# A change to a kernel

A Trainium2 kernel in raw Bass for eight cores. Each change is traced through the code before it is run; then its result is given, and at the end why.

## The inputs

From the reference program:

~~~python
kernel_name = 'mk_recurrent_d1_jaxref_4096_5c5c5e'
def setup_inputs(seed: int = 0):
    np.random.seed(seed)
    _w = jnp.asarray
    def _L0_attn_setup():
        import jax, jax.numpy as jnp
        import numpy as np
        BLOCK_H = 32
        BLOCK_W = 32
        N_FEAT = 4096
        K_FEAT = 4096
        key = jax.random.key(seed)
        k1, k2, k3 = jax.random.split(key, 3)
        data = jax.random.normal(k1, (4, 1024, K_FEAT), dtype=jnp.float32)
        weight = jax.random.normal(k2, (N_FEAT, K_FEAT), dtype=jnp.float32) * 0.02
        nb, kb = (N_FEAT // BLOCK_H, K_FEAT // BLOCK_W)
        block_pattern = jax.random.randint(k3, (nb, kb), 0, 2, dtype=jnp.int32)
        mask = jnp.repeat(jnp.repeat(block_pattern, BLOCK_H, axis=0), BLOCK_W, axis=1)
        return {'data': data, 'weight': weight, 'mask': mask}
    _L0_attn_in = _L0_attn_setup()
    def _L0_ffn_setup():
        import jax, jax.numpy as jnp
        import numpy as np
        HIDDEN = 4096
        INTER = 11008
        B, S = (2, 1024)
        key = jax.random.key(seed)
        ks = jax.random.split(key, 7)
        x = jax.random.normal(ks[0], (B, S, HIDDEN), dtype=jnp.float32)
        w_gate = jax.random.randint(ks[1], (INTER, HIDDEN), -127, 128, dtype=jnp.int32)
        w_up = jax.random.randint(ks[2], (INTER, HIDDEN), -127, 128, dtype=jnp.int32)
        w_down = jax.random.randint(ks[3], (HIDDEN, INTER), -127, 128, dtype=jnp.int32)
        s_gate = jax.random.uniform(ks[4], (INTER,), dtype=jnp.float32) * 0.02 + 0.001
        s_up = jax.random.uniform(ks[5], (INTER,), dtype=jnp.float32) * 0.02 + 0.001
        s_down = jax.random.uniform(ks[6], (HIDDEN,), dtype=jnp.float32) * 0.02 + 0.001
        return {'x': x, 'w_gate': w_gate, 's_gate': s_gate, 'w_up': w_up, 's_up': s_up, 'w_down': w_down, 's_down': s_down}
    _L0_ffn_in = _L0_ffn_setup()
    _d = {
        "L0_attn_data": _L0_attn_in["data"],
        "L0_attn_weight": _L0_attn_in["weight"],
        "L0_attn_mask": _L0_attn_in["mask"],
        "L0_ffn_w_gate": _L0_ffn_in["w_gate"],
        "L0_ffn_s_gate": _L0_ffn_in["s_gate"],
        "L0_ffn_w_up": _L0_ffn_in["w_up"],
        "L0_ffn_s_up": _L0_ffn_in["s_up"],
        "L0_ffn_w_down": _L0_ffn_in["w_down"],
        "L0_ffn_s_down": _L0_ffn_in["s_down"],
    }
    _x0 = _d["L0_attn_data"]
    _d["L0_attn_data"] = jax.random.normal(jax.random.fold_in(jax.random.key(seed), 1), (4, 2048, 4096), dtype=_x0.dtype)
    del _x0
    return _d
~~~

## The kernel

This version passes the check below.

~~~python
import numpy as np
import ml_dtypes
from contextlib import ExitStack
import concourse.bass as bass
import concourse.mybir as mybir
from concourse.bass_utils import run_bass_kernel_spmd
F32 = mybir.dt.float32
F16 = mybir.dt.float16
BF16 = mybir.dt.bfloat16
I32 = mybir.dt.int32
AF = mybir.ActivationFunctionType
ALU = mybir.AluOpType
AX = mybir.AxisListType
NCORES = 8
T = 1024
D = 4096
NI = 11008
NPR = 43
EPS = 1e-5
NA, NC = 2 * NPR, 16
UC, UD = NA, NA + NC
KCH = (15, 14, 14)
KOF = (0, 15, 29)
NU = UD + 48
BANK = (0, 1, 2, 0, 1, 2, 3)
SPROD = (0, 1, 2, 5, 6)
SIN = ((0, 1, 1), (2, 3, 1), (2, 1, 1), (3, 1, -1), (0, 2, -1))
TTS = (0, 4, 1, 5, 2, 6, 3, 7)
def kind(n):
    if n < UC:
        return "u" if n % 2 else "g"
    return "c" if n < UD else "d"
def npass(n):
    return (n - UD) // 16
def nks(n):
    return KCH[npass(n)] if n >= UD else 16
def build_nc():
    nc = bass.Bass("TRN2", target_bir_lowering=False)
    din = lambda n, s, d: nc.dram_tensor(n, s, d, kind="ExternalInput").ap()
    d_x = din("x", [T, D], F32)
    d_xT = din("xT", [16, 128, 2048], F32)
    d_hwt = din("hwt", [16, 4, 128, 2048], F32)
    d_mask = din("mask", [D, D], I32)
    d_hwg = din("hwg", [NPR, 4, 128, 2048], I32)
    d_hwu = din("hwu", [NPR, 4, 128, 2048], I32)
    d_hwd = [din(f"hwd{c}", [16, 4, 128, KCH[c] * 128], I32) for c in range(3)]
    d_sg = din("sgc", [128, NA], F32)
    d_su = din("suc", [128, NA], F32)
    d_sd = din("sdc", [128, 32], F32)
    d_e32 = din("e32f", [128, D], BF16)
    d_gm4 = din("gmat4", [128, 4], F32)
    d_idn = din("identh", [128, 128], F16)
    d_out = nc.dram_tensor("outT", [16, 128, 2048], F32, kind="ExternalOutput").ap()
    d_h = nc.dram_tensor("hcd", [7, 128, NPR * 512], BF16, kind="Internal").ap()
    d_s = nc.dram_tensor("sTd", [16, 128, 2048], BF16, kind="Internal").ap()
    d_pt = nc.dram_tensor("ptd", [16, 128, 2048], F32, kind="Internal").ap()
    with ExitStack() as top:
        sem = lambda n: top.enter_context(nc.semaphore(n))
        sems = lambda n, k: [sem(f"{n}{i}") for i in range(k)]
        cst_ld = sems("cst_ld", 5)
        x_ld = sems("x_ld", 6)
        sqv, rst, agg, nrm_a, nrm_p = sem("sqv"), sem("rst"), sem("agg"), sem("nrm_a"), sem("nrm_p")
        bns, rcp = sem("bns"), sem("rcp")
        ptr, xcp, xcmb = sem("ptr"), sem("xcp"), sem("xcmb")
        w_ld = sems("w_ld", 8)
        s_ok, prod, cp = sem("s_ok"), sem("prod"), sem("cp")
        q1, r1, q2, r2 = sem("q1"), sem("r1"), sem("q2"), sem("r2")
        t11, o11, t22, o22 = sem("t11"), sem("o11"), sem("t22"), sem("o22")
        sil_ok, hs, cmb, hc_st = sem("sil_ok"), sem("hs"), sem("cmb"), sem("hc_st")
        mk_ld = sems("mk_ld", 2)
        mred, mmm, mth, mex, mcp, e32_ld = (sem("mred"), sem("mmm"), sem("mth"), sem("mex"),
                                            sem("mcp"), sem("e32_ld"))
        wt_ld = sems("wt_ld", 3)
        wm, cc, s_st = sem("wm"), sem("cc"), sem("s_st")
        hx_ld = sems("hx_ld", 7)
        dcp, d21, d12 = sem("dcp"), sem("d21"), sem("d12")
        o_st = sems("o_st", 2)
        pt_ld, st_ld, xt_ld = sem("pt_ld"), sem("st_ld"), sem("xt_ld")
        gsl, fmul, fadd = sem("gsl"), sem("fmul"), sem("fadd")
        base = (nc.sbuf_base + 63) // 64 * 64
        at = lambda n, s, d, o: nc.alloc_sbuf_tensor_at(n, s, d, offset=base + o)
        K = 1024
        X = [at(f"X{i}", [128, 8192], F16, 16 * K * i) for i in range(7)]
        H = [at(f"H{i}", [128, 8192], BF16, 16 * K * i) for i in range(7)]
        f0 = 112 * K
        raw = [at(f"raw{i}", [128, 2048], BF16, f0 + 4 * K * i) for i in range(4)]
        f0 += 16 * K
        sg_c = at("sg_c", [128, NA], F32, f0)
        su_c = at("su_c", [128, NA], F32, f0 + 352)
        sd_c = at("sd_c", [128, 32], F32, f0 + 704)
        gm4 = at("gm4", [128, 4], F32, f0 + 832)
        idn = at("idn", [128, 128], F16, f0 + 864)
        bmf = at("bmf", [128, 128], BF16, f0 + 1120)
        red = [at(f"red{i}", [128, 128], F32, f0 + 1376 + 512 * i) for i in range(2)]
        bst = [at(f"bst{i}", [128, 48], F32, f0 + 2400 + 192 * i) for i in range(2)]
        mv = at("mv", [128, 16], F32, f0 + 2784)
        sqt = at("sqt", [128, 8], F32, f0 + 2848)
        rstd = at("rstd", [128, 8], F32, f0 + 2880)
        nmr = at("nmr", [128, 8], F32, f0 + 2912)
        epsc = at("epsc", [128, 1], F32, f0 + 2944)
        u0 = f0 + 3 * K
        xs = [at(f"xs{i}", [128, D], F32, u0 + o * K) for i, o in enumerate((16, 32, 0))]
        xn = [at(f"xn{i}", [128, D], F16, u0 + (48 + 8 * i) * K) for i in range(2)]
        tm12 = at("tm12", [128, 2048], F16, u0 + 64 * K)
        tm21 = at("tm21", [128, 2048], F16, u0 + 68 * K)
        S = [at(f"S{i}", [128, 2048], BF16, u0 + 4 * K * i) for i in range(4)]
        raw += [at(f"raw{4 + i}", [128, 2048], BF16, u0 + (16 + 4 * i) * K) for i in range(4)]
        m2, m5, m1 = [at(n, [128, 512], F32, u0 + o * K) for n, o in (("m2", 32), ("m5", 34), ("m1", 36))]
        C11 = at("C11", [128, 512], F32, u0 + 38 * K)
        C22 = at("C22", [128, 512], F32, u0 + 40 * K)
        st = at("st", [128, 2048], BF16, u0 + 38 * K)
        mk = [at(f"mk{i}", [128, 1024], I32, u0 + (42 + 4 * i) * K) for i in range(2)]
        e32 = at("e32", [128, D], BF16, u0 + 42 * K)
        me = at("me", [128, 4096], BF16, u0 + 50 * K)
        sil = at("sil", [128, 2048], F32, u0 + 58 * K)
        hc = at("hc", [128, 7 * 512], BF16, u0 + 66 * K)
        hb = at("hb", [128, 1024], BF16, u0 + 73 * K)
        wts = [at(f"wts{i}", [128, 2048], F32, u0 + o * K) for i, o in enumerate((42, 58, 66))]
        ot = [at(f"ot{i}", [128, 2048], F32, u0 + o * K) for i, o in enumerate((42, 58))]
        pt = at("pt", [128, 2048], F32, u0 + 50 * K)
        xt = at("xt", [128, 2048], F32, u0 + 66 * K)
        bk = [nc.alloc_psum_tensor(f"bk{i}", [128, 512], F32) for i in range(8)]
        trb = [b.bitcast(F16) for b in bk]
        def bank(n, s):
            return bk[(4 * n + s) % 7]
        def slot(n, b):
            return (4 * n + b) % 8
        def w_cnt(n, b):
            return 16 * sum(1 for m in range(n % 2, n + 1, 2) if kind(m) != "c")
        def x4(t, j):
            return t[:, :].rearrange("p (k t) -> p k t", t=512)[:, :, j * 128:(j + 1) * 128]
        def k16(t):
            return t[:, :].rearrange("p (k t) -> p k t", t=128)
        WT_SLOT = [0] * 4 + [(i + 1) % 3 for i in range(60)]
        WT_USE = [sum(1 for j in range(i + 1) if WT_SLOT[j] == WT_SLOT[i]) for i in range(64)]
        WT_PREV = [max([j for j in range(i) if WT_SLOT[j] == WT_SLOT[i]], default=None) for i in range(64)]
        with nc.Block("all") as blk:
            @blk.sync
            def _(sy):
                def xload(tt):
                    for h in range(2):
                        if tt >= 3:
                            sy.wait_ge(nrm_p if h else nrm_a, tt - 2)
                        sy.dma_start(xs[tt % 3][:, h * 2048:(h + 1) * 2048],
                                     d_x[TTS[tt] * 128:(TTS[tt] + 1) * 128, h * 2048:(h + 1) * 2048]
                                     ).then_inc(x_ld[2 * (tt % 3) + h], 16)
                xload(0)
                for i, (t, d) in enumerate([(idn, d_idn), (sg_c, d_sg), (su_c, d_su), (sd_c, d_sd),
                                            (gm4, d_gm4)]):
                    sy.dma_start(t[:, :], d).then_inc(cst_ld[i], 16)
                for tt in range(1, 8):
                    xload(tt)
                sy.wait_ge(nrm_a, 8)
                sy.wait_ge(nrm_p, 8)
                sy.wait_ge(ptr, 32)
                for c in range(128):
                    if c >= 2:
                        sy.wait_ge(mred, c - 1)
                    sy.dma_start(mk[c % 2][:, :],
                                 d_mask[(c // 4) * 128:(c // 4 + 1) * 128, (c % 4) * 1024:(c % 4 + 1) * 1024]
                                 ).then_inc(mk_ld[c % 2], 16)
                sy.wait_ge(mred, 128)
                sy.dma_start(e32[:, :], d_e32).then_inc(e32_ld, 16)
                for i in range(64):
                    if i == 0:
                        sy.wait_ge(mex, 8)
                    elif WT_PREV[i] is not None:
                        sy.wait_ge(wm, WT_PREV[i] + 1)
                    else:
                        sy.wait_ge(hs, 4 * NPR)
                        sy.wait_ge(cmb, 5 * NPR)
                        sy.wait_ge(hc_st, 16 * NPR)
                    sy.dma_start(wts[WT_SLOT[i]][:, :], d_hwt[i // 4, i % 4]
                                 ).then_inc(wt_ld[WT_SLOT[i]], 16)
                sy.wait_ge(hc_st, 16 * NPR)
                def hload(c, i):
                    sy.wait_ge(prod, 7 * (UD + 16 * c - 1) + i + 1)
                    sy.dma_start(H[i][:, 0:KCH[c] * 512],
                                 d_h[i, :, KOF[c] * 512:(KOF[c] + KCH[c]) * 512]).then_inc(hx_ld[i], 16)
                def pload(n):
                    v = (n - UD) % 16
                    first = n == UD + 16
                    if first:
                        sy.wait_ge(wm, 64)
                    else:
                        sy.wait_ge(d12, n - UD - 16)
                        sy.wait_ge(r2, n - UD - 16)
                    p = n - 16
                    sy.wait_ge(o_st[p % 2], 16 * ((p - UD) // 2 + 1))
                    sy.dma_start(pt[:, :], d_pt[v]).then_inc(pt_ld, 16)
                def sxload(n):
                    v = (n - UD) % 16
                    if n == UD + 32:
                        sy.wait_ge(s_st, 16 * 16)
                        sy.wait_ge(wm, 64)
                    else:
                        sy.wait_ge(fadd, 2 * (n - UD - 32))
                    sy.dma_start(st[:, :], d_s[v]).then_inc(st_ld, 16)
                    sy.dma_start(xt[:, :], d_xT[v]).then_inc(xt_ld, 16)
                for i in range(7):
                    hload(0, i)
                for c in (1, 2):
                    for i in range(5):
                        hload(c, i)
                    pload(UD + 16 * c)
                    for i in (5, 6):
                        hload(c, i)
                    for v in range(16):
                        if c == 2:
                            sxload(UD + 32 + v)
                        if v < 15:
                            pload(UD + 16 * c + v + 1)
                for i in range(2):
                    sy.wait_ge(o_st[i], 16 * 24)
            @blk.gpsimd
            def _(gp):
                def wload(n):
                    for b in range(4):
                        if n in (0, 1):
                            if n == 1:
                                gp.wait_ge(nrm_a, 7)
                                gp.wait_ge(nrm_p, 7)
                        else:
                            m = n - 2
                            gp.wait_ge(s_ok, 5 * m + (5, 4, 5, 4)[b])
                            if b in (1, 2):
                                gp.wait_ge(prod, 7 * m + (0, 4, 5)[b])
                        k = nks(n) * 128
                        if kind(n) == "d":
                            src = d_hwd[npass(n)][(n - UD) % 16, b]
                        else:
                            src = (d_hwg if kind(n) == "g" else d_hwu)[n // 2, b]
                        gp.dma_start(raw[slot(n, b)][:, 0:k], src).then_inc(w_ld[slot(n, b)], 16)
                for tt in range(8):
                    gp.wait_ge(rcp, tt + 1)
                    gp.wait_ge(x_ld[2 * (tt % 3) + 1], 16 * (tt // 3 + 1))
                    if tt >= 2:
                        gp.wait_ge(ptr, 4 * (tt - 2) + 4)
                    gp.tensor_scalar(xn[tt % 2][:, 2048:], xs[tt % 3][:, 2048:], mv[:, 2 * tt:2 * tt + 1],
                                     rstd[:, tt:tt + 1], ALU.subtract, ALU.mult).then_inc(nrm_p, 1)
                    if tt == 5:
                        wload(0)
                for n in range(1, NU):
                    if kind(n) != "c":
                        wload(n)
            @blk.tensor
            def _(te):
                te.wait_ge(cst_ld[0], 16)
                for tt in range(8):
                    for k in range(4):
                        te.wait_ge(nrm_p if k >= 2 else nrm_a, tt + 1)
                        if tt >= 2:
                            te.wait_ge(xcp, 4 * (tt - 2) + k + 1)
                        for c in range(8):
                            ins = te.transpose(trb[4 * (tt % 2) + k][:, c * 128:(c + 1) * 128],
                                               xn[tt % 2][:, (8 * k + c) * 128:(8 * k + c + 1) * 128],
                                               idn[:, :])
                        ins.then_inc(ptr, 1)
                te.wait_ge(cst_ld[4], 16)
                for n in range(NU):
                    kd = kind(n)
                    nk = nks(n)
                    for i in range(7):
                        if i in SPROD:
                            o = 5 * n + SPROD.index(i)
                            te.wait_ge(s_ok, o + 1)
                            A = S[o % 4]
                        else:
                            b = 1 if i == 3 else 2
                            if kd == "c":
                                te.wait_ge(wm, 4 * (n - UC) + b + 1)
                            else:
                                te.wait_ge(w_ld[slot(n, b)], w_cnt(n, b))
                            A = raw[slot(n, b)]
                        if n == 0:
                            if i < 2:
                                te.wait_ge(xcp, (26, 32)[i])
                            else:
                                te.wait_ge(xcmb, 15 + (0, 0, 2, 1, 3, 5, 4)[i])
                        if kd == "d" and (n - UD) % 16 == 0:
                            te.wait_ge(hx_ld[i], 16 * (npass(n) + 1))
                        B = H[i] if kd == "d" else X[i]
                        s = BANK[i]
                        if i in (0, 1, 2, 6):
                            e = 4 * n + s - 7
                            if e >= 0:
                                te.wait_ge(o22 if e % 4 in (1, 3) else o11, e // 4 + 1)
                        else:
                            te.wait_ge(cp, 3 * n + i - 2)
                        for k in range(nk):
                            ins = te.matmul(bank(n, s)[:, :], A[:, k * 128:(k + 1) * 128],
                                            B[:, k * 512:(k + 1) * 512],
                                            start=(k == 0 and i in (0, 1, 2, 6)), stop=(k == nk - 1),
                                            skip_group_check=True)
                        ins.then_inc(prod, 1)
                        if i == 0 and n < 2 * 40:
                            pr = n // 2
                            if kd == "u" and pr < 32:
                                te.wait_ge(mred, 4 * pr + 4)
                                if pr >= 1:
                                    te.wait_ge(mth, pr)
                                te.matmul(bk[7][:, 0:4], red[pr % 2][:, :], gm4[:, :],
                                          start=True, stop=True).then_inc(mmm, 1)
                            if kd == "g" and pr >= 32:
                                e = pr - 32
                                te.wait_ge(e32_ld, 16)
                                te.wait_ge(mth, 32)
                                if e >= 1:
                                    te.wait_ge(mcp, e)
                                for k in range(4):
                                    kt = 4 * e + k
                                    ins = te.matmul(bk[7][:, k * 128:(k + 1) * 128],
                                                    e32[:, kt * 128:(kt + 1) * 128], bmf[:, :],
                                                    start=True, stop=True, skip_group_check=True)
                                ins.then_inc(mex, 1)
            @blk.scalar
            def _(sc):
                def copies(tt):
                    jp, th = tt // 2, tt % 2
                    j = TTS[tt] % 4
                    for k in range(4):
                        sc.wait_ge(ptr, 4 * tt + k + 1)
                        if th == 0:
                            dst = x4(X[0], j)[:, 8 * k:8 * k + 8, :] if k < 2 else k16(tm21)[:, 8 * k - 16:8 * k - 8, :]
                        else:
                            dst = k16(tm12)[:, 8 * k:8 * k + 8, :] if k < 2 else x4(X[1], j)[:, 8 * k - 16:8 * k - 8, :]
                        if jp >= 1 and (th == 0) == (k >= 2):
                            sc.wait_ge(xcmb, 5 * jp)
                        sc.activation(dst, trb[4 * th + k][:, :].rearrange("p (k t) -> p k t", t=128),
                                      AF.Copy).then_inc(xcp, 1)
                for tt in range(8):
                    sc.wait_ge(agg, tt + 1)
                    sc.activation(sqt[:, tt:tt + 1], mv[:, 2 * tt + 1:2 * tt + 2], AF.Sqrt,
                                  bias=epsc[:, 0:1]).then_inc(sqv, 1)
                    sc.wait_ge(rst, tt + 1)
                    sc.wait_ge(x_ld[2 * (tt % 3)], 16 * (tt // 3 + 1))
                    if tt >= 2:
                        sc.wait_ge(ptr, 4 * (tt - 2) + 2)
                    sc.activation(xn[tt % 2][:, 0:2048], xs[tt % 3][:, 0:2048], AF.Identity,
                                  bias=nmr[:, tt:tt + 1], scale=rstd[:, tt:tt + 1]).then_inc(nrm_a, 1)
                    if tt >= 1:
                        copies(tt - 1)
                copies(7)
                sc.wait_ge(xcmb, 20)
                for n in range(NU):
                    kd = kind(n)
                    v = (n - UD) % 16
                    ps = npass(n) if kd == "d" else -1
                    sc.wait_ge(prod, 7 * n + 1)
                    if n >= 1:
                        sc.wait_ge(o11, n)
                    sc.activation(m2[:, :], bank(n, 0)[:, :], AF.Copy).then_inc(cp, 1)
                    if kd in "gc" and n >= 2 and n <= UC:
                        pr = n // 2 - 1
                        sc.wait_ge(cmb, 5 * pr + 5)
                        sc.dma_start(d_h[:, :, pr * 512:(pr + 1) * 512].rearrange("i p t -> p i t"),
                                     hc[:, :].rearrange("p (i t) -> p i t", i=7)).then_inc(hc_st, 16)
                    if n > UC and n <= UD:
                        sc.wait_ge(cc, 2 * (n - UC))
                        sc.wait_ge(o22, n)
                        sc.dma_start(d_s[n - 1 - UC], st[:, :]).then_inc(s_st, 16)
                    if n > UD and n <= UD + 32:
                        sc.wait_ge(o22, n)
                        if n <= UD + 16:
                            sc.wait_ge(dcp, 2 * (n - UD))
                        sc.dma_start(d_pt[(n - 1 - UD) % 16], ot[(n - 1) % 2][:, :]
                                     ).then_inc(o_st[(n - 1) % 2], 16)
                    sc.wait_ge(prod, 7 * n + 2)
                    sc.activation(m5[:, :], bank(n, 1)[:, :], AF.Copy).then_inc(cp, 1)
                    sc.wait_ge(prod, 7 * n + 3)
                    if n >= 1:
                        sc.wait_ge(o22, n)
                    sc.activation(m1[:, :], bank(n, 2)[:, :], AF.Copy).then_inc(cp, 1)
                    if kd == "g":
                        pr = n // 2
                        col = sg_c[:, 2 * pr:2 * pr + 1], sg_c[:, 2 * pr + 1:2 * pr + 2]
                        if 32 <= pr < 40:
                            e = pr - 32
                            sc.wait_ge(mex, e + 1)
                            sc.activation(
                                me[:, :].rearrange("p (n k b) -> p k n b", n=32, k=32)[:, 4 * e:4 * e + 4],
                                bk[7][:, :].rearrange("p (k n b) -> p k n b", k=4, n=32),
                                AF.Copy).then_inc(mcp, 1)
                        if n == 0:
                            sc.wait_ge(cst_ld[1], 16)
                        sc.wait_ge(prod, 7 * n + 4)
                        if pr >= 1:
                            sc.wait_ge(hs, 4 * pr)
                        sc.activation(sil[:, 1024:1536], bank(n, 0)[:, :], AF.Silu, scale=col[1]
                                      ).then_inc(sil_ok, 1)
                        sc.wait_ge(prod, 7 * n + 5)
                        sc.activation(sil[:, 512:1024], bank(n, 1)[:, :], AF.Silu, scale=col[0]
                                      ).then_inc(sil_ok, 1)
                        sc.wait_ge(o11, n + 1)
                        sc.activation(sil[:, 0:512], C11[:, :], AF.Silu, scale=col[0]).then_inc(sil_ok, 1)
                        sc.wait_ge(o22, n + 1)
                        sc.activation(sil[:, 1536:2048], C22[:, :], AF.Silu, scale=col[1]).then_inc(sil_ok, 1)
                    if kd == "c":
                        sc.wait_ge(prod, 7 * n + 4)
                        if n > UC:
                            sc.wait_ge(s_st, 16 * (n - UC))
                        else:
                            sc.wait_ge(hs, 4 * NPR)
                        sc.activation(st[:, 1024:1536], bank(n, 0)[:, :], AF.Copy).then_inc(cc, 1)
                        sc.wait_ge(prod, 7 * n + 5)
                        sc.activation(st[:, 512:1024], bank(n, 1)[:, :], AF.Copy).then_inc(cc, 1)
                    if ps == 0:
                        sc.wait_ge(prod, 7 * n + 4)
                        if n >= UD + 2:
                            sc.wait_ge(o_st[n % 2], 16 * ((n - UD) // 2))
                        else:
                            sc.wait_ge(wm, 64)
                        sc.activation(ot[n % 2][:, 1024:1536], bank(n, 0)[:, :], AF.Copy).then_inc(dcp, 1)
                        sc.wait_ge(prod, 7 * n + 5)
                        sc.activation(ot[n % 2][:, 512:1024], bank(n, 1)[:, :], AF.Copy).then_inc(dcp, 1)
                    if ps == 2:
                        col = sd_c[:, 2 * v:2 * v + 1], sd_c[:, 2 * v + 1:2 * v + 2]
                        o = ot[n % 2]
                        sc.wait_ge(d21, n - UD - 15)
                        sc.activation(o[:, 1024:1536], o[:, 1024:1536], AF.Silu, scale=col[1]).then_inc(gsl, 1)
                        sc.wait_ge(d12, n - UD - 15)
                        sc.activation(o[:, 512:1024], o[:, 512:1024], AF.Silu, scale=col[0]).then_inc(gsl, 1)
                        sc.wait_ge(o11, n + 1)
                        sc.activation(o[:, 0:512], o[:, 0:512], AF.Silu, scale=col[0]).then_inc(gsl, 1)
                        if v >= 1:
                            sc.wait_ge(fadd, 2 * v)
                            sc.dma_start(d_out[v - 1], ot[(n - 1) % 2][:, :]).then_inc(o_st[(n - 1) % 2], 16)
                        sc.wait_ge(o22, n + 1)
                        sc.activation(o[:, 1536:2048], o[:, 1536:2048], AF.Silu, scale=col[1]).then_inc(gsl, 1)
                sc.wait_ge(fadd, 32)
                sc.dma_start(d_out[15], ot[(NU - 1) % 2][:, :]).then_inc(o_st[(NU - 1) % 2], 16)
            @blk.vector
            def _(ve):
                ve.memset(epsc[:, :], EPS).then_inc(bns, 1)
                def stats(tt):
                    for g in range(8):
                        if g % 4 == 0:
                            ve.wait_ge(x_ld[2 * (tt % 3) + g // 4], 16 * (tt // 3 + 1))
                        ve.bn_stats(bst[tt % 2][:, 6 * g:6 * g + 6],
                                    xs[tt % 3][:, g * 512:(g + 1) * 512]).then_inc(bns, 1)
                    ve.wait_ge(bns, 1 + 8 * (tt + 1))
                    ve.bn_aggr(mv[:, 2 * tt:2 * tt + 2], bst[tt % 2][:, :]).then_inc(agg, 1)
                def rs(tt):
                    ve.wait_ge(sqv, tt + 1)
                    ve.reciprocal(rstd[:, tt:tt + 1], sqt[:, tt:tt + 1]).then_inc(rcp, 1)
                    ve.wait_ge(rcp, tt + 1)
                    ve.scalar_tensor_tensor(nmr[:, tt:tt + 1], mv[:, 2 * tt:2 * tt + 1], -1.0,
                                            rstd[:, tt:tt + 1], ALU.mult, ALU.mult).then_inc(rst, 1)
                def xcombos(tt):
                    j = TTS[tt] % 4
                    ve.wait_ge(xcp, 4 * tt + 4)
                    if tt % 2 == 0:
                        ve.tensor_tensor(x4(X[3], j), k16(tm21), x4(X[0], j), ALU.subtract).then_inc(xcmb, 1)
                    else:
                        ve.tensor_tensor(x4(X[2], j), x4(X[0], j), x4(X[1], j), ALU.add).then_inc(xcmb, 1)
                        ve.tensor_tensor(x4(X[4], j), k16(tm12), x4(X[1], j), ALU.subtract).then_inc(xcmb, 1)
                        ve.tensor_tensor(x4(X[6], j), x4(X[0], j), k16(tm12), ALU.add).then_inc(xcmb, 1)
                        ve.tensor_tensor(x4(X[5], j), k16(tm21), x4(X[1], j), ALU.add).then_inc(xcmb, 1)
                for tt in range(8):
                    stats(tt)
                    if tt >= 2:
                        xcombos(tt - 2)
                    rs(tt)
                xcombos(6)
                xcombos(7)
                def ssum(n, j):
                    if n >= NU:
                        return
                    b0, b1, sg = SIN[j]
                    for b in (b0, b1):
                        if kind(n) == "c":
                            ve.wait_ge(wm, 4 * (n - UC) + b + 1)
                        else:
                            ve.wait_ge(w_ld[slot(n, b)], w_cnt(n, b))
                    o = 5 * n + j
                    if o >= 4:
                        ve.wait_ge(prod, 7 * ((o - 4) // 5) + SPROD[(o - 4) % 5] + 1)
                    else:
                        ve.wait_ge(nrm_a, 8)
                        ve.wait_ge(nrm_p, 8)
                    k = nks(n) * 128
                    ve.tensor_tensor(S[o % 4][:, 0:k], raw[slot(n, b0)][:, 0:k], raw[slot(n, b1)][:, 0:k],
                                     ALU.add if sg > 0 else ALU.subtract).then_inc(s_ok, 1)
                def maskw(n, b):
                    i = 4 * (n - UC) + b
                    ve.wait_ge(wt_ld[WT_SLOT[i]], 16 * WT_USE[i])
                    ve.wait_ge(mcp, 8)
                    m = n - 2
                    ve.wait_ge(s_ok, 5 * m + (5, 4, 5, 4)[b])
                    if b in (1, 2):
                        ve.wait_ge(prod, 7 * m + (0, 4, 5)[b])
                    nt = 2 * (n - UC) + (1, 1, 0, 0)[b]
                    half = (0, 1, 0, 1)[b]
                    mb = bass.AP(me.ap().tensor, nt * 128 + half * 64, [[4096, 128], [1, 64], [0, 32]])
                    ve.tensor_tensor(raw[slot(n, b)][:, :].rearrange("p (a c) -> p a c", c=32),
                                     wts[WT_SLOT[i]][:, :].rearrange("p (a c) -> p a c", c=32),
                                     mb, ALU.mult).then_inc(wm, 1)
                def mreduce(c):
                    ve.wait_ge(mk_ld[c % 2], 16 * (c // 2 + 1))
                    if c >= 8:
                        ve.wait_ge(mmm, c // 4 - 1)
                    ve.tensor_reduce(red[(c // 4) % 2][:, (c % 4) * 32:(c % 4 + 1) * 32],
                                     mk[c % 2][:, :].rearrange("p (s e) -> p s e", e=32),
                                     AX.X, ALU.add).then_inc(mred, 1)
                def fin_mul(n):
                    o = ot[n % 2]
                    w = n - UD - 32
                    ve.wait_ge(gsl, 4 * w + 4)
                    ve.wait_ge(st_ld, 16 * (w + 1))
                    for h in range(2):
                        ve.tensor_tensor(o[:, h * 1024:(h + 1) * 1024], o[:, h * 1024:(h + 1) * 1024],
                                         st[:, h * 1024:(h + 1) * 1024], ALU.mult).then_inc(fmul, 1)
                def fin_add(n):
                    o = ot[n % 2]
                    w = n - UD - 32
                    ve.wait_ge(xt_ld, 16 * (w + 1))
                    for h in range(2):
                        ve.wait_ge(fmul, 2 * w + h + 1)
                        ve.tensor_tensor(o[:, h * 1024:(h + 1) * 1024], o[:, h * 1024:(h + 1) * 1024],
                                         xt[:, h * 1024:(h + 1) * 1024], ALU.add).then_inc(fadd, 1)
                for j in range(4):
                    ssum(0, j)
                for n in range(NU):
                    kd = kind(n)
                    pr = n // 2
                    ps = npass(n) if kd == "d" else -1
                    nxc = UC <= n + 1 < UD
                    o = ot[n % 2]
                    ssum(n, 4)
                    if nxc and n >= UC:
                        maskw(n + 1, 0)
                    if n == UC - 1:
                        maskw(UC, 2)
                    if nxc and n >= UC:
                        maskw(n + 1, 1)
                    ssum(n + 1, 0)
                    ve.wait_ge(cp, 3 * n + 2)
                    ve.tensor_tensor(m2[:, :], m2[:, :], m5[:, :], ALU.add).then_inc(q1, 1)
                    if nxc and n >= UC:
                        maskw(n + 1, 2)
                    if nxc:
                        maskw(n + 1, 3)
                    ssum(n + 1, 1)
                    ve.wait_ge(cp, 3 * n + 3)
                    ve.wait_ge(q1, n + 1)
                    ve.tensor_tensor(m1[:, :], m1[:, :], m2[:, :], ALU.subtract).then_inc(r1, 1)
                    if ps >= 1:
                        w = n - UD - 15
                        ve.wait_ge(pt_ld, 16 * w)
                        ve.wait_ge(r1, n + 1)
                        ve.tensor_tensor(m2[:, :], m2[:, :], pt[:, 0:512], ALU.subtract).then_inc(q2, 1)
                        ve.tensor_tensor(m1[:, :], m1[:, :], pt[:, 1536:2048], ALU.add).then_inc(r2, 1)
                    if kd == "g" and pr < 32:
                        mreduce(4 * pr)
                        mreduce(4 * pr + 1)
                    if kd == "u":
                        if pr < 32:
                            ve.wait_ge(mmm, pr + 1)
                            ve.tensor_scalar(bmf[:, 4 * pr:4 * pr + 4], bk[7][:, 0:4], 0.0, None,
                                             ALU.is_gt).then_inc(mth, 1)
                        if n == 1:
                            ve.wait_ge(cst_ld[2], 16)
                        ve.wait_ge(prod, 7 * n + 4)
                        ve.wait_ge(sil_ok, 4 * pr + 1)
                        if pr >= 1:
                            ve.wait_ge(cmb, 5 * pr)
                        ve.scalar_tensor_tensor(hb[:, 0:512], bank(n, 0)[:, :], su_c[:, 2 * pr + 1:2 * pr + 2],
                                                sil[:, 1024:1536], ALU.mult, ALU.mult).then_inc(hs, 1)
                    if ps >= 1:
                        ve.wait_ge(prod, 7 * n + 4)
                        ve.wait_ge(o_st[n % 2], 16 * ((n - UD) // 2))
                        ve.tensor_tensor(o[:, 1024:1536], bank(n, 0)[:, :], pt[:, 1024:1536],
                                         ALU.add).then_inc(d21, 1)
                    if ps == 2 and n > UD + 32:
                        fin_mul(n - 1)
                    if n == UC - 2:
                        maskw(UC, 0)
                    if kd == "g" and pr < 32:
                        mreduce(4 * pr + 2)
                        mreduce(4 * pr + 3)
                    if kd == "u":
                        ve.wait_ge(prod, 7 * n + 5)
                        ve.wait_ge(sil_ok, 4 * pr + 2)
                        ve.scalar_tensor_tensor(hb[:, 512:1024], bank(n, 1)[:, :], su_c[:, 2 * pr:2 * pr + 1],
                                                sil[:, 512:1024], ALU.mult, ALU.mult).then_inc(hs, 1)
                    if ps >= 1:
                        ve.wait_ge(prod, 7 * n + 5)
                        ve.tensor_tensor(o[:, 512:1024], bank(n, 1)[:, :], pt[:, 512:1024],
                                         ALU.add).then_inc(d12, 1)
                    if ps == 2 and n > UD + 32:
                        fin_add(n - 1)
                    ve.wait_ge(prod, 7 * n + 6)
                    ve.wait_ge(q1, n + 1)
                    if ps >= 1:
                        ve.wait_ge(q2, n - UD - 15)
                    ve.tensor_tensor(m2[:, :], bank(n, 2)[:, :], m2[:, :], ALU.subtract).then_inc(t11, 1)
                    if kd == "g":
                        ve.wait_ge(sil_ok, 4 * pr + 2)
                        dst = C11[:, :]
                    if kd == "u":
                        ve.wait_ge(sil_ok, 4 * pr + 4)
                        dst = C11[:, :]
                    if kd == "c":
                        ve.wait_ge(cc, 2 * (n - UC) + 2)
                        dst = st[:, 0:512]
                    if kd == "d":
                        if ps == 0:
                            ve.wait_ge(dcp, 2 * (n - UD) + 2)
                        dst = o[:, 0:512]
                    ve.wait_ge(t11, n + 1)
                    ve.tensor_tensor(dst, m2[:, :], bank(n, 0)[:, :], ALU.add).then_inc(o11, 1)
                    ssum(n + 1, 2)
                    if kd == "u":
                        ve.wait_ge(o11, n + 1)
                        if pr >= 1:
                            ve.wait_ge(hc_st, 16 * pr)
                        ve.scalar_tensor_tensor(hc[:, 0:512], C11[:, :], su_c[:, 2 * pr:2 * pr + 1],
                                                sil[:, 0:512], ALU.mult, ALU.mult).then_inc(hs, 1)
                        ve.wait_ge(hs, 4 * pr + 3)
                        ve.tensor_tensor(hc[:, 3072:3584], hc[:, 0:512], hb[:, 512:1024],
                                         ALU.add).then_inc(cmb, 1)
                        ve.tensor_tensor(hc[:, 1536:2048], hb[:, 0:512], hc[:, 0:512],
                                         ALU.subtract).then_inc(cmb, 1)
                    if n == UC - 2:
                        maskw(UC, 1)
                    ve.wait_ge(prod, 7 * n + 7)
                    ve.wait_ge(r1, n + 1)
                    if ps >= 1:
                        ve.wait_ge(r2, n - UD - 15)
                    ve.tensor_tensor(m1[:, :], bank(n, 3)[:, :], m1[:, :], ALU.add).then_inc(t22, 1)
                    dst = {"g": C22[:, :], "u": C22[:, :], "c": st[:, 1536:2048], "d": o[:, 1536:2048]}[kd]
                    ve.wait_ge(t22, n + 1)
                    ve.tensor_tensor(dst, m1[:, :], bank(n, 1)[:, :], ALU.add).then_inc(o22, 1)
                    ssum(n + 1, 3)
                    if kd == "u":
                        ve.wait_ge(o22, n + 1)
                        ve.scalar_tensor_tensor(hc[:, 512:1024], C22[:, :], su_c[:, 2 * pr + 1:2 * pr + 2],
                                                sil[:, 1536:2048], ALU.mult, ALU.mult).then_inc(hs, 1)
                        ve.wait_ge(hs, 4 * pr + 4)
                        ve.tensor_tensor(hc[:, 1024:1536], hc[:, 0:512], hc[:, 512:1024],
                                         ALU.add).then_inc(cmb, 1)
                        ve.tensor_tensor(hc[:, 2048:2560], hb[:, 512:1024], hc[:, 512:1024],
                                         ALU.subtract).then_inc(cmb, 1)
                        ve.tensor_tensor(hc[:, 2560:3072], hb[:, 0:512], hc[:, 512:1024],
                                         ALU.add).then_inc(cmb, 1)
                fin_mul(NU - 1)
                fin_add(NU - 1)
    nc.finalize()
    return nc
_NC_CACHE = None
def kernel(L0_attn_data, L0_attn_weight, L0_attn_mask, L0_ffn_w_gate, L0_ffn_s_gate,
           L0_ffn_w_up, L0_ffn_s_up, L0_ffn_w_down, L0_ffn_s_down):
    global _NC_CACHE
    asc = np.ascontiguousarray
    x2 = np.asarray(L0_attn_data, dtype=np.float32).reshape(NCORES * T, D)
    w = np.asarray(L0_attn_weight, dtype=np.float32)
    mask = asc(np.asarray(L0_attn_mask, dtype=np.int32))
    wg = np.asarray(L0_ffn_w_gate, dtype=np.int32)
    wu = np.asarray(L0_ffn_w_up, dtype=np.int32)
    wd = np.asarray(L0_ffn_w_down, dtype=np.int32)
    sg = np.asarray(L0_ffn_s_gate, dtype=np.float32)
    su = np.asarray(L0_ffn_s_up, dtype=np.float32)
    sd = np.asarray(L0_ffn_s_down, dtype=np.float32)
    def blocks(a):
        n = a.shape[0] // 256
        b = a.reshape(n, 2, 128, 2, 16, 128).transpose(0, 1, 3, 5, 4, 2)
        return asc(np.stack([b[:, 1, 0], b[:, 1, 1], b[:, 0, 0], b[:, 0, 1]], 1).reshape(n, 4, 128, 2048))
    wdr = wd.reshape(16, 2, 128, NPR, 2, 128)
    def dblocks(c):
        b = wdr[:, :, :, KOF[c]:KOF[c] + KCH[c]].transpose(0, 1, 4, 5, 3, 2)
        return asc(np.stack([b[:, 1, 0], b[:, 1, 1], b[:, 0, 0], b[:, 0, 1]], 1).reshape(16, 4, 128, KCH[c] * 128))
    c = np.arange(D)
    p = np.arange(128)[:, None]
    shared = dict(hwt=blocks(w), mask=mask, hwg=blocks(wg), hwu=blocks(wu),
                  hwd0=dblocks(0), hwd1=dblocks(1), hwd2=dblocks(2),
                  sgc=asc(sg.reshape(NA, 128).T), suc=asc(su.reshape(NA, 128).T),
                  sdc=asc(sd.reshape(32, 128).T),
                  e32f=(c // 32 == p).astype(ml_dtypes.bfloat16),
                  gmat4=(np.arange(4) == p // 32).astype(np.float32),
                  identh=np.eye(128, dtype=np.float16))
    in_maps = []
    for ci in range(NCORES):
        xc = asc(x2[ci * T:(ci + 1) * T])
        xT = asc(xc.T.reshape(16, 2, 128, 1024).transpose(0, 2, 1, 3).reshape(16, 128, 2048))
        in_maps.append(dict(x=xc, xT=xT, **shared))
    if _NC_CACHE is None:
        _NC_CACHE = build_nc()
    res = run_bass_kernel_spmd(_NC_CACHE, in_maps, core_ids=list(range(NCORES)))
    out = np.concatenate([np.asarray(r["outT"]).reshape(16, 128, 2, 1024).transpose(0, 2, 1, 3).reshape(D, T).T
                          for r in res.results], axis=0)
    return asc(out.reshape(4, 2048, D).astype(np.float32))
~~~

## The check

Each version is built for the chip and then run in the instruction-level simulator with its race detector on. The run must end, and the outputs must be finite and agree with the reference within bounds. A version can fail by a data race, a semaphore race, a deadlock, NaN or inf, wrong values, a read of memory that it has not written, or a refusal by the build. The simulator fills memory that was never written with NaN and refuses most reads of bytes that still belong to an earlier tile.

## Change 1, to the kernel above

~~~diff
--- before.py
+++ after.py
@@ -57,9 +57,9 @@
     with ExitStack() as top:
         sem = lambda n: top.enter_context(nc.semaphore(n))
         sems = lambda n, k: [sem(f"{n}{i}") for i in range(k)]
-        cst_ld = sems("cst_ld", 5)
+        cst_ld = sems("cst_ld", 6)
         x_ld = sems("x_ld", 6)
-        sqv, rst, agg, nrm_a, nrm_p = sem("sqv"), sem("rst"), sem("agg"), sem("nrm_a"), sem("nrm_p")
+        rst, agg, nrm_a, nrm_p = sem("rst"), sem("agg"), sem("nrm_a"), sem("nrm_p")
         bns, rcp = sem("bns"), sem("rcp")
         ptr, xcp, xcmb = sem("ptr"), sem("xcp"), sem("xcmb")
         w_ld = sems("w_ld", 8)
@@ -94,10 +94,9 @@
         red = [at(f"red{i}", [128, 128], F32, f0 + 1376 + 512 * i) for i in range(2)]
         bst = [at(f"bst{i}", [128, 48], F32, f0 + 2400 + 192 * i) for i in range(2)]
         mv = at("mv", [128, 16], F32, f0 + 2784)
-        sqt = at("sqt", [128, 8], F32, f0 + 2848)
+        mhalf = at("mhalf", [128, 1], F32, f0 + 2944)
         rstd = at("rstd", [128, 8], F32, f0 + 2880)
         nmr = at("nmr", [128, 8], F32, f0 + 2912)
-        epsc = at("epsc", [128, 1], F32, f0 + 2944)
         u0 = f0 + 3 * K
         xs = [at(f"xs{i}", [128, D], F32, u0 + o * K) for i, o in enumerate((16, 32, 0))]
         xn = [at(f"xn{i}", [128, D], F16, u0 + (48 + 8 * i) * K) for i in range(2)]
@@ -140,7 +139,9 @@
                 def xload(tt):
                     for h in range(2):
                         if tt >= 3:
-                            sy.wait_ge(nrm_p if h else nrm_a, tt - 2)
+                            sy.wait_ge(nrm_a, 2 * (tt - 3) + h + 1)
+                            if h:
+                                sy.wait_ge(nrm_p, tt - 2)
                         sy.dma_start(xs[tt % 3][:, h * 2048:(h + 1) * 2048],
                                      d_x[TTS[tt] * 128:(TTS[tt] + 1) * 128, h * 2048:(h + 1) * 2048]
                                      ).then_inc(x_ld[2 * (tt % 3) + h], 16)
@@ -150,7 +151,7 @@
                     sy.dma_start(t[:, :], d).then_inc(cst_ld[i], 16)
                 for tt in range(1, 8):
                     xload(tt)
-                sy.wait_ge(nrm_a, 8)
+                sy.wait_ge(nrm_a, 16)
                 sy.wait_ge(nrm_p, 8)
                 sy.wait_ge(ptr, 32)
                 for c in range(128):
@@ -218,7 +219,7 @@
                     for b in range(4):
                         if n in (0, 1):
                             if n == 1:
-                                gp.wait_ge(nrm_a, 7)
+                                gp.wait_ge(nrm_a, 14)
                                 gp.wait_ge(nrm_p, 7)
                         else:
                             m = n - 2
@@ -231,12 +232,18 @@
                         else:
                             src = (d_hwg if kind(n) == "g" else d_hwu)[n // 2, b]
                         gp.dma_start(raw[slot(n, b)][:, 0:k], src).then_inc(w_ld[slot(n, b)], 16)
+                gp.memset(mhalf[:, :], -0.5).then_inc(cst_ld[5], 1)
+                gp.wait_ge(cst_ld[5], 1)
                 for tt in range(8):
-                    gp.wait_ge(rcp, tt + 1)
+                    gp.wait_ge(agg, 2 * tt + 2)
+                    gp.tensor_tensor(rstd[:, tt:tt + 1], mv[:, 2 * tt + 1:2 * tt + 2], mhalf[:, 0:1],
+                                     ALU.pow).then_inc(rcp, 1)
+                    gp.tensor_scalar(nmr[:, tt:tt + 1], mv[:, 2 * tt:2 * tt + 1], rstd[:, tt:tt + 1], -1.0,
+                                     ALU.mult, ALU.mult).then_inc(rst, 1)
                     gp.wait_ge(x_ld[2 * (tt % 3) + 1], 16 * (tt // 3 + 1))
                     if tt >= 2:
                         gp.wait_ge(ptr, 4 * (tt - 2) + 4)
-                    gp.tensor_scalar(xn[tt % 2][:, 2048:], xs[tt % 3][:, 2048:], mv[:, 2 * tt:2 * tt + 1],
+                    gp.tensor_scalar(xn[tt % 2][:, 3072:], xs[tt % 3][:, 3072:], mv[:, 2 * tt:2 * tt + 1],
                                      rstd[:, tt:tt + 1], ALU.subtract, ALU.mult).then_inc(nrm_p, 1)
                     if tt == 5:
                         wload(0)
@@ -248,7 +255,10 @@
                 te.wait_ge(cst_ld[0], 16)
                 for tt in range(8):
                     for k in range(4):
-                        te.wait_ge(nrm_p if k >= 2 else nrm_a, tt + 1)
+                        if k == 3:
+                            te.wait_ge(nrm_p, tt + 1)
+                        else:
+                            te.wait_ge(nrm_a, 2 * tt + (1, 1, 2)[k])
                         if tt >= 2:
                             te.wait_ge(xcp, 4 * (tt - 2) + k + 1)
                         for c in range(8):
@@ -329,15 +339,13 @@
                         sc.activation(dst, trb[4 * th + k][:, :].rearrange("p (k t) -> p k t", t=128),
                                       AF.Copy).then_inc(xcp, 1)
                 for tt in range(8):
-                    sc.wait_ge(agg, tt + 1)
-                    sc.activation(sqt[:, tt:tt + 1], mv[:, 2 * tt + 1:2 * tt + 2], AF.Sqrt,
-                                  bias=epsc[:, 0:1]).then_inc(sqv, 1)
                     sc.wait_ge(rst, tt + 1)
-                    sc.wait_ge(x_ld[2 * (tt % 3)], 16 * (tt // 3 + 1))
-                    if tt >= 2:
-                        sc.wait_ge(ptr, 4 * (tt - 2) + 2)
-                    sc.activation(xn[tt % 2][:, 0:2048], xs[tt % 3][:, 0:2048], AF.Identity,
-                                  bias=nmr[:, tt:tt + 1], scale=rstd[:, tt:tt + 1]).then_inc(nrm_a, 1)
+                    for lo, hi in ((0, 2048), (2048, 3072)):
+                        sc.wait_ge(x_ld[2 * (tt % 3) + lo // 2048], 16 * (tt // 3 + 1))
+                        if tt >= 2:
+                            sc.wait_ge(ptr, 4 * (tt - 2) + hi // 1024)
+                        sc.activation(xn[tt % 2][:, lo:hi], xs[tt % 3][:, lo:hi], AF.Identity,
+                                      bias=nmr[:, tt:tt + 1], scale=rstd[:, tt:tt + 1]).then_inc(nrm_a, 1)
                     if tt >= 1:
                         copies(tt - 1)
                 copies(7)
@@ -431,21 +439,17 @@
                 sc.dma_start(d_out[15], ot[(NU - 1) % 2][:, :]).then_inc(o_st[(NU - 1) % 2], 16)
             @blk.vector
             def _(ve):
-                ve.memset(epsc[:, :], EPS).then_inc(bns, 1)
                 def stats(tt):
                     for g in range(8):
                         if g % 4 == 0:
                             ve.wait_ge(x_ld[2 * (tt % 3) + g // 4], 16 * (tt // 3 + 1))
                         ve.bn_stats(bst[tt % 2][:, 6 * g:6 * g + 6],
                                     xs[tt % 3][:, g * 512:(g + 1) * 512]).then_inc(bns, 1)
-                    ve.wait_ge(bns, 1 + 8 * (tt + 1))
+                    ve.wait_ge(bns, 8 * (tt + 1))
                     ve.bn_aggr(mv[:, 2 * tt:2 * tt + 2], bst[tt % 2][:, :]).then_inc(agg, 1)
-                def rs(tt):
-                    ve.wait_ge(sqv, tt + 1)
-                    ve.reciprocal(rstd[:, tt:tt + 1], sqt[:, tt:tt + 1]).then_inc(rcp, 1)
-                    ve.wait_ge(rcp, tt + 1)
-                    ve.scalar_tensor_tensor(nmr[:, tt:tt + 1], mv[:, 2 * tt:2 * tt + 1], -1.0,
-                                            rstd[:, tt:tt + 1], ALU.mult, ALU.mult).then_inc(rst, 1)
+                    ve.wait_ge(agg, 2 * tt + 1)
+                    ve.tensor_scalar(mv[:, 2 * tt + 1:2 * tt + 2], mv[:, 2 * tt + 1:2 * tt + 2], EPS, None,
+                                     ALU.add).then_inc(agg, 1)
                 def xcombos(tt):
                     j = TTS[tt] % 4
                     ve.wait_ge(xcp, 4 * tt + 4)
@@ -460,7 +464,6 @@
                     stats(tt)
                     if tt >= 2:
                         xcombos(tt - 2)
-                    rs(tt)
                 xcombos(6)
                 xcombos(7)
                 def ssum(n, j):
@@ -476,7 +479,7 @@
                     if o >= 4:
                         ve.wait_ge(prod, 7 * ((o - 4) // 5) + SPROD[(o - 4) % 5] + 1)
                     else:
-                        ve.wait_ge(nrm_a, 8)
+                        ve.wait_ge(nrm_a, 16)
                         ve.wait_ge(nrm_p, 8)
                     k = nks(n) * 128
                     ve.tensor_tensor(S[o % 4][:, 0:k], raw[slot(n, b0)][:, 0:k], raw[slot(n, b1)][:, 0:k],
~~~

### Trace

1. The hunks, in order.
- `cst_ld` grows from 5 to 6 semaphores and `sqv` goes.
- `sqt` and `epsc` go. `mhalf` [128,1] F32 takes offset f0+2944.
- `xload` waits use `nrm_a` at two counts per tile, and `nrm_p` for half 1.
- The sync engine's wait before the mask loads becomes `nrm_a` 16. `wload(1)` waits for `nrm_a` 14.
- GpSimd gains a memset of `mhalf`, a wait on `cst_ld[5]`, a `pow` into `rstd`, and a `tensor_scalar` into `nmr`. Its normalised share shrinks to columns 3072 to 4095.
- The PE waits split as k = 0, 1, 2 on `nrm_a` and k = 3 on `nrm_p`.
- ScalarE drops the Sqrt and normalises 0:2048 and 2048:3072.
- VectorE drops the epsilon memset and `rs`, and adds epsilon in place in `mv`. The `bns` counts drop by 1 and `agg` counts twice per tile.
- `ssum` waits for `nrm_a` 16.

2. Memory of the constants. `mhalf` takes f0+2944 to 2948, the four bytes of the removed `epsc`. `rstd` is 2880 to 2912 and `nmr` is 2912 to 2944, so nothing overlaps. No remaining line names `sqt`, `epsc` or `sqv`. `mhalf` is written by `gp.memset(mhalf[:, :], -0.5).then_inc(cst_ld[5], 1)` and read only after `gp.wait_ge(cst_ld[5], 1)`. The sync loop's `enumerate` still uses only indices 0 to 4. Closed.

3. VectorE statistics. With the memset gone, `bns` is 8 after tile 0 and 64 after tile 7, and `ve.wait_ge(bns, 8 * (tt + 1))` matches. `bn_aggr` raises `agg` to 2tt+1. The in-place add waits for that and raises it to 2tt+2. At tile 3 the counts are 7 and 8. `bst[tt % 2]` is rewritten two tiles later, after that wait on `agg` has shown `bn_aggr` complete. GpSimd's `gp.wait_ge(agg, 2 * tt + 2)` therefore sees the variance with epsilon. Closed.

4. ScalarE's split. For tile 0 the halves wait on `x_ld[0]` and `x_ld[1]` at 16. For tile 7 (tt % 3 = 1) they wait on `x_ld[2]` and `x_ld[3]` at 48. `nrm_a` counts 2tt+1, then 2tt+2. Reuse of `xn[tt % 2]` waits `ptr` 4(tt-2)+2 for columns below 2048 and +3 for columns up to 3072. Each transpose group k covers 1024 columns, so groups 0, 1 and then 2 of tile tt-2 have finished reading. GpSimd waits for +4. Closed.

5. The PE's reads. `(1, 1, 2)[k]` gives `nrm_a` 2tt+1 for columns 0 to 2047 and 2tt+2 for 2048 to 3071. k = 3 takes `nrm_p` tt+1. At tt = 5 these are 11, 11, 12 and 6. Writers and counts agree.

6. Reuse of `xs`. For tt = 3, h = 0 waits `nrm_a` 1 and h = 1 waits `nrm_a` 2 and `nrm_p` 1. For tt = 7 the waits are 9, 10 and 5, meaning tile 4, which shared slot 1. Could `bn_stats` still be reading? ScalarE normalises only after `rst`, which follows `agg`, which follows all eight `bns`. That closes it.

7. Overlays. `raw4` to `raw7` lie at u0+16K to 32K, which is `xs[0]`, last used by tile 6. `nrm_a` 14 and `nrm_p` 7 mean tiles 0 to 6 are done. `S` lies over `xs[2]`, last used by tile 5, and waits for 16 and 8. `mk` lies over the end of `xs[1]` and part of `xn[0]`; sync waits for 16, 8 and `ptr` 32. Closed.

8. Is there a cycle? GpSimd at tile tt needs `ptr` of tile tt-2, which needs `xcp` of tile tt-4. ScalarE issues `copies(tt-4)` after its norm of tile tt-3. `copies(2)` needs `xcmb` 5, from `xcombos(1)`, which VectorE issues in iteration 3 after `stats(3)`; `xload(3)` needs only tile 0. `copies(4)` needs `xcmb` 10 from iteration 5 in the same way. `wload(0)` at tt = 5 has no wait. No cycle appears.

9. The new GpSimd chain:
`gp.tensor_tensor(rstd[:, tt:tt + 1], ..., ALU.pow).then_inc(rcp, 1)`
`gp.tensor_scalar(nmr[:, tt:tt + 1], ..., rstd[:, tt:tt + 1], -1.0, ...).then_inc(rst, 1)`
For tile 0 the first writes `rstd` column 0 and the next reads it as its per-partition scalar. What orders the read after the write? `rcp` reaches 1 on completion, but the removed lines held both waits on `rcp`, `gp.wait_ge(rcp, tt + 1)` on GpSimd and the one in `rs` on VectorE. In the new version `rcp` is incremented eight times and waited on nowhere.

10. Does GpSimd program order suffice? The Trainium skill's GPSIMD page says that completion gates what waits on the instruction's semaphore and does not hold back the next Pool instruction. Its measured stale read concerns partitions written by a different core. Here each core reads its own 16 partitions, so that measured case does not apply directly. The page gives no guarantee that a `[P,1]` scalar operand is fetched after the previous instruction's write has drained. It says a write is done only when it has landed in SBUF rather than been pushed. No printed line supplies an order.

11. The same exposure occurs at the large `gp.tensor_scalar` into `xn`, which reads `rstd` as a scalar. Only the `nmr` instruction lies between, followed by waits on `x_ld` and, from tile 2, `ptr` of tile tt-2. None tracks `rcp`. For tile 7 the `ptr` wait is 24, about tile 5. The memset of `mhalf`, a same-engine write then read, did receive a wait; `rstd` did not.

12. ScalarE reads both `nmr` and `rstd` after `rst`. The increment comes from the `nmr` instruction, which follows `pow` on the same FIFO engine, so its cover for `rstd` rests on GpSimd completing in order as well.

13. Legality. `pow` is elementwise on three [128,1] fp32 SBUF operands, with no PSUM involved. The Trainium skill does not say whether GpSimd accepts `pow`. The arithmetic is (var + eps)^-0.5 and -mean·rstd, which matches the old result. No unwritten byte is read if the chain runs in order.

14. Weighing. Counts, overlays and values hold. The open place is `rstd`: written by the Pool `pow` and read by the next Pool instruction, with `rcp` left without a waiter. It is met at tile 0 on every schedule, so a race report there is the forecast. The chief doubt is that each core touches only its own partitions, and the detector may count Pool program order as enough.

Verdict before the run: it fails with a data race (chance of passing: 33 in 100).

### Result

The version failed with a data race.

~~~text
RaceCondition: Single-core race (core 0)
READ(rstd_73) without proper synchronization with prior op WRITE(rstd_73) which is Pool instruction #6, but this READ is only synchronized with Pool instructions through #5.
Prior Instruction I-765 :  PL TensorTensor out=[dt.float32@rstd_73_set:[[8, 128], [1, 1]]] in=[dt.float32@mv_71_set+1:[[16, 128], [1, 1]], dt.float32@mhalf_72_set:[[1, 128], [1, 1]]] op=AluOpType.pow  update:S[rcp]++1
Current Instruction I-766 :  PL TensorScalarPtr out=[dt.float32@nmr_74_set:[[8, 128], [1, 1]]] in=[dt.float32@mv_71_set:[[16, 128], [1, 1]], dt.float32@rstd_73_set:[[8, 128], [1, 1]], -1] op0=AluOpType.mult reverse0=False op1=AluOpType.mult reverse1=False apply_transpose=False is_tensor_scalar_addr=False is_scalar_tensor_tensor=False is_tensor_tensor_scan=False negate_second_output=False  update:S[rst]++1
~~~

## Trying a fix

Step 9 found this fault. I-765, Pool instruction #6, is tile 0's `pow` write of `rstd_73`. I-766, the `nmr` instruction, reads it while synchronized only through #5. A wait on `rcp` between them also covers the later `xn` read and, through `rst`, ScalarE's.

~~~diff
--- before.py
+++ after.py
@@ -239,4 +239,5 @@
                     gp.tensor_tensor(rstd[:, tt:tt + 1], mv[:, 2 * tt + 1:2 * tt + 2], mhalf[:, 0:1],
                                      ALU.pow).then_inc(rcp, 1)
+                    gp.wait_ge(rcp, tt + 1)
                     gp.tensor_scalar(nmr[:, tt:tt + 1], mv[:, 2 * tt:2 * tt + 1], rstd[:, tt:tt + 1], -1.0,
                                      ALU.mult, ALU.mult).then_inc(rst, 1)
~~~

`pow` raises `rcp` once per tile, so the wait at `tt + 1` is exact and needs only an instruction already issued; it adds no cycle. Every read of `rstd` then follows its write, on ScalarE by way of `rst`. The recounted `nrm_a`, `agg` and `ptr` waits hold. The remaining risk is a later fault, or a value difference from `pow`, that the early stop at tile 0 hid. Chance of passing: 91 in 100.

The patched version passed the check.

The run passes, so the simulator accepts the added order and every later count and value, `pow` included; it was not run on a chip. The patch cures the fault: each tile's `nmr` instruction waits for that tile's `pow`. It gives up only the chance for those two Pool instructions to overlap and keeps the whole change. The printed code shows no other place to mend.

## Why change 1 failed

The deciding rule is that on GpSimd a same-engine read after a write needs a semaphore wait or an explicit drain between them. The race detector enforces it here, and the Trainium skill's GPSIMD page says completion does not hold back the next Pool instruction. Before the change, `ve.wait_ge(rcp, tt + 1)` in `rs` protected the `nmr` instruction, and `gp.wait_ge(rcp, tt + 1)` protected GpSimd's read into `xn`.

On a chip, all operands of the pair start at partition 0, so each core reads partitions it wrote itself. The skill page's measured stale read is for partitions written by a different core, so harm here is unclear; not run on a chip.

The trace in hindsight. The forecast was right, by the right cause. Steps 9 and 10 decided it: `rcp` "is incremented eight times and waited on nowhere", and no printed line orders the pair.

Recounted, these hold: `agg` is 7 and 8 at tile 3 (step 3), the `nrm_a` waits for tile 7's load are 9 and 10 and its `nrm_p` wait is 5 (step 6), and tile 7's `ptr` wait on GpSimd is 24 (step 11).

The failing run settles step 14's doubt: the detector does not count Pool program order as enough. The patched version settles step 13's doubt about `pow` for the build and simulator only. The exposure in step 11 is absent from the patched version, because the added wait stands before the `xn` instruction.

To carry over. When a change moves a chain of small operations onto GpSimd, check that a semaphore wait or an explicit drain between each result's producer and every later Pool instruction that reads it covers the producer's completion, and that a semaphore still incremented has not lost its last waiter.
